# A change to a kernel

A Trainium2 kernel in Tile for eight cores. Each change is traced through the code before it is run; then its result is given, and at the end why.

## The inputs

From the reference program:

~~~python
kernel_name = 'mk_hybrid_d1_jaxref_r8_5f1b7d'
~~~

The reference program's inputs, by name, type and shape, before any split over the cores:

~~~text
L0_attn_a_x: bfloat16 [8, 512, 128]
L0_attn_a_w_qkv: bfloat16 [128, 384]
L0_attn_a_b_qkv: bfloat16 [384]
L0_attn_a_w_out: bfloat16 [128, 128]
L0_attn_a_b_out: bfloat16 [128]
L0_attn_a_ln_g: bfloat16 [128]
L0_attn_a_ln_b: bfloat16 [128]
L0_attn_b_Wq: bfloat16 [128, 128]
L0_attn_b_Wk: bfloat16 [128, 128]
L0_attn_b_Wv: bfloat16 [128, 128]
L0_attn_b_Wo: bfloat16 [128, 128]
L0_ffn_Wr: bfloat16 [8, 128]
L0_ffn_br: bfloat16 [8]
L0_ffn_W1: bfloat16 [8, 512, 128]
L0_ffn_b1: bfloat16 [8, 512]
L0_ffn_W2: bfloat16 [8, 128, 512]
L0_ffn_b2: bfloat16 [8, 128]
L0_ffn_ln_w: bfloat16 [128]
L0_ffn_ln_b: bfloat16 [128]
~~~

## The kernel

This version passes the check below.

~~~python
import numpy as np
import ml_dtypes
import concourse.bass as bass
import concourse.tile as tile
from concourse import mybir
F = mybir.dt.float32
B = mybir.dt.bfloat16
R = mybir.dt.float32r
ACT = mybir.ActivationFunctionType
ALU = mybir.AluOpType
AX = mybir.AxisListType
def input_shard_spec():
    return {"L0_attn_a_x": (("core_a", "core_b", "hbm"), None, None)}
def _consts():
    ident = np.eye(128, dtype=np.float32)
    cent = ident - 1.0 / 128.0
    blk = np.full((128, 128), -1e30, np.float32)
    for h in range(16):
        blk[8 * h:8 * h + 8, 8 * h:8 * h + 8] = 0.0
    caus = np.where(np.arange(128)[:, None] > np.arange(128)[None, :], -1e30, 0.0).astype(np.float32)
    fold = ident.copy()
    fold[:, 127] = -1.0
    fold[127, :] = 0.0
    rows = np.zeros((128, 3), np.float32)
    r = np.arange(128) % 32
    rows[:, 0] = (r == 24)
    rows[:, 1] = np.where((r >= 16) & (r < 24), -1.0, np.where(r == 24, 1.0, 0.0))
    rows[:, 2] = np.where((r >= 8) & (r < 16), -1.0, 0.0)
    return np.concatenate([ident, fold.T, caus, cent, blk, fold, rows, -ident[:, 0:8]], axis=1).astype(ml_dtypes.bfloat16)
def kernel(tc, ins, outs):
    nc = tc.nc
    V, A, G, T, S = nc.vector, nc.scalar, nc.gpsimd, nc.tensor, nc.sync
    I = {k[3:]: v for k, v in ins.items()}
    cb_d = nc.inline_tensor(_consts(), name="cb_np")
    with tc.sbuf_pool(name="per", bufs=1) as P, tc.sbuf_pool(name="wk", bufs=2) as W, \
            tc.psum_pool(name="big", bufs=2) as PB, tc.psum_pool(name="ac", bufs=1) as PA, tc.psum_pool(name="sm", bufs=1) as PS, \
            tc.psum_pool(name="half", bufs=2) as PY:
        def per(name, shape, dt):
            return P.tile(shape, dt, name=name)
        def view(t, shape):
            n = int(np.prod(shape[1:]))
            v = t[0:shape[0], 0:n]
            if len(shape) == 3:
                v = v.rearrange("p (a b) -> p a b", b=shape[2])
            return v
        def sm(shape, dt=F):
            return view(PS.tile([128, 512 if dt == F else 1024], dt, name="sm", tag="sm"), shape)
        def acc(shape):
            return view(PA.tile([128, 512], F, name="acc", tag="acc"), shape)
        def big(shape):
            return view(PB.tile([128, 1024], F, name="big", tag="big"), shape)
        def half(shape):
            return view(PY.tile([128, 512], F, name="half", tag="half"), shape)
        x = per("x", [128, 4, 128], B)
        cb = per("cb", [128, 779], B)
        wqkv = per("wqkv", [128, 384], B)
        gb = per("gb", [128, 2], B)
        brow = per("brow", [1, 512], B)
        wout = per("wout", [128, 128], B)
        w1n = per("w1n", [128, 32, 128], B)
        w1t = per("w1t", [128, 32, 128], B)
        w2t = per("w2t", [128, 4, 8, 128], B)
        wrn = per("wrn", [8, 128], B)
        brr = per("brr", [128, 8], B)
        b2p = per("b2p", [128, 128], B)
        lnwb = per("lnwb", [128, 2, 128], B)
        bw = per("bw", [128, 4, 128], B)
        row = lambda ap: ap.rearrange("(a d) -> a d", a=1)
        col = lambda ap: ap.rearrange("(p a) -> p a", a=1)
        zb = per("zb", [128, 512], B)
        G.memset(zb[:], 0.0)
        G.memset(brr[:], 0.0)
        G.memset(b2p[:], 0.0)
        S.dma_start(out=x[:], in_=I["attn_a_x"][0].rearrange("(h p b) d -> p h b d", p=128, b=2))
        A.dma_start(out=cb[:], in_=cb_d[:, :])
        A.dma_start(out=wqkv[:], in_=I["attn_a_w_qkv"][:, :])
        S.dma_start(out=gb[:, 0:1], in_=col(I["attn_a_ln_g"]))
        S.dma_start(out=gb[:, 1:2], in_=col(I["attn_a_ln_b"]))
        S.dma_start(out=brow[:, 0:384], in_=row(I["attn_a_b_qkv"]))
        S.dma_start(out=wout[:], in_=I["attn_a_w_out"][:, :])
        S.dma_start(out=brow[:, 384:512], in_=row(I["attn_a_b_out"]))
        S.dma_start_transpose(out=w1n[:].rearrange("p a b -> p (a b)"), in_=I["ffn_W1"].rearrange("e f d -> (e f) d"))
        S.dma_start(out=w1t[127:128, :, :], in_=I["ffn_b1"].rearrange("e (c p) -> (e c) p", p=128).unsqueeze(0))
        S.dma_start(out=wrn[:], in_=I["ffn_Wr"][:, :])
        S.dma_start(out=brr[127:128, :], in_=row(I["ffn_br"]))
        S.dma_start_transpose(out=w2t[:].rearrange("p c e h -> p c (e h)"), in_=I["ffn_W2"].rearrange("e h f -> (e h) f"))
        S.dma_start(out=b2p[0:8, :], in_=I["ffn_b2"][:, :])
        S.dma_start(out=lnwb[:, 0, :], in_=row(I["ffn_ln_w"]).broadcast_to([128, 128]))
        S.dma_start(out=lnwb[:, 1, :], in_=row(I["ffn_ln_b"]).broadcast_to([128, 128]))
        for i, n in enumerate(("Wq", "Wk", "Wv", "Wo")):
            S.dma_start(out=bw[:, i, :], in_=I["attn_b_" + n][:, :])
        identb, unfoldb, causb = cb[:, 0:128], cb[:, 128:256], cb[:, 256:384]
        centb, blkb, foldb = cb[:, 384:512], cb[:, 512:640], cb[:, 640:768]
        ident = per("ident", [128, 128], F)
        foldr = per("foldr", [128, 128], R)
        rows = per("rows", [128, 3], F)
        ones_row = per("ones_row", [1, 128], B)
        mhalf = per("mhalf", [128, 8], F)
        dum = per("dum", [128, 8], F)
        cwpad = per("cwpad", [128, 4, 128], B)
        vx = per("vx", [128, 4, 16, 9], B)
        wqP = per("wqP", [128, 512], R)
        wkP = per("wkP", [128, 512], R)
        wvt = per("wvt", [128, 128], R)
        wot = per("wot", [128, 128], B)
        wrt = per("wrt", [128, 8], R)
        xhb = [per("xhb%d" % h, [128, 256], B) for h in range(2)]
        xhr = [per("xhr%d" % h, [128, 256], R) for h in range(2)]
        xaT = per("xaT", [128, 512], R)
        kp = per("kp", [128, 4, 512], B)
        qs = per("qs", [128, 4, 512], B)
        x1 = per("x1", [128, 4, 128], F)
        x2 = [per("x2%d" % h, [128, 2, 128], F) for h in range(2)]
        x3 = [per("x3%d" % h, [128, 2, 128], F) for h in range(2)]
        x4 = [per("x4%d" % h, [128, 2, 128], B) for h in range(2)]
        every = [per("every%d" % h, [128, 8, 256], B) for h in range(2)]
        E = mybir.EngineType
        def rsqrt(out, in_):
            G.tensor_tensor(out=out, in0=in_, in1=mhalf[:, 0:in_.shape[1]], op=ALU.pow)
        class Stats:
            def __init__(self, blocks, eps, nm):
                n = len(blocks)
                st = W.tile([128, n, 6], F, name="st_" + nm, tag="st")
                self.ag = ag = W.tile([128, n, 2], F, name="ag_" + nm, tag="ag")
                ve = W.tile([128, n], F, name="ve_" + nm, tag="ve")
                self.rs = W.tile([128, n], F, name="rs_" + nm, tag="rs")
                for i, b in enumerate(blocks):
                    V.bn_stats(out=st[:, i, :], in_=b)
                for i in range(n):
                    V.bn_aggr(out=ag[:, i, :], in_=st[:, i, :])
                V.tensor_scalar(out=ve[:], in0=ag[:, :, 1], scalar1=eps, scalar2=None, op0=ALU.add)
                rsqrt(self.rs[:], ve[:])
        class Norm:
            def __init__(self, nm, xs):
                self.nm, self.xs = nm, xs
            def a(self):
                self.s = Stats([self.xs[:, b, :] for b in range(2)], 1e-5, self.nm)
            def b(self, eng=V):
                self.xh = W.tile([128, 2, 128], F, name="xh_" + self.nm, tag="xh")
                for b in range(2):
                    eng.tensor_scalar(out=self.xh[:, b, :], in0=self.xs[:, b, :], scalar1=self.s.ag[:, b, 0:1], scalar2=self.s.rs[:, b:b + 1],
                                    op0=ALU.subtract, op1=ALU.mult)
            def c(self):
                self.xp = sm([128, 256])
                for b in range(2):
                    T.transpose(self.xp[:, 128 * b:128 * b + 128], self.xh[:, b, :], ident[:])
        with tc.manual_schedule(engines={E.PE, E.Activation, E.DVE, E.Pool}):
            V.memset(mhalf[:], -0.5)
            V.memset(ones_row[:], 1.0)
            A.activation(dum[:], mhalf[:], ACT.Exp)
            for h in range(2):
                V.tensor_scalar(out=xhr[h][96:128, :], in0=zb[96:128, 0:256], scalar1=1.0, scalar2=None, op0=ALU.add)
                G.memset(xhb[h][96:128, :], 1.0)
            G.memset(cwpad[:], 0.0)
            wu = big([128, 1024])
            for k in range(8):
                T.matmul(wu[:, 512 * (k % 2):512 * (k % 2) + 512], lhsT=zb[:, 0:128], rhs=zb[:], start=True, stop=True)
            st = per("st_x", [128, 4, 6], F)
            ag = per("ag_x", [128, 4, 2], F)
            for b in range(4):
                V.bn_stats(out=st[:, b, :], in_=x[:, b, :])
            for b in range(4):
                V.bn_aggr(out=ag[:, b, :], in_=st[:, b, :])
            v2 = per("v2", [128, 8], F)
            V.tensor_scalar(out=v2[:, 0:4], in0=ag[:, :, 1], scalar1=1.0 + 1e-5, scalar2=1e-10, op0=ALU.mult, op1=ALU.add)
            r2 = per("r2", [128, 8], F)
            rsqrt(r2[:, 0:4], v2[:, 0:4])
            V.tensor_scalar(out=v2[:, 4:8], in0=ag[:, :, 1], scalar1=1e-5, scalar2=None, op0=ALU.add)
            rsqrt(r2[:, 4:8], v2[:, 4:8])
            xTp = sm([128, 512], B)
            for b in range(4):
                T.transpose(xTp[:, 128 * b:128 * b + 128], x[:, b, :], identb)
            xT = per("xT", [128, 512], B)
            gf = per("gf", [128, 2], F)
            V.tensor_copy(gf[:], gb[:])
            gc = per("gc", [128, 128], F)
            V.tensor_scalar(out=gc[:], in0=centb, scalar1=gf[:, 0:1], scalar2=None, op0=ALU.mult)
            wf = per("wf", [128, 384], F)
            A.copy(wf[:], wqkv[:])
            kvp = big([128, 2, 512])
            T.matmul(kvp[:, 0, 0:256], lhsT=gc[:], rhs=wf[:, 128:384], start=True, stop=True)
            cbp = kvp[:, 1, 0:256]
            T.matmul(cbp, lhsT=gb[:, 1:2].broadcast_to([128, 128]), rhs=wqkv[:, 128:384], start=True, stop=False)
            T.matmul(cbp, lhsT=ones_row[:], rhs=brow[:, 128:384], start=False, stop=True)
            A.copy(xT[:], xTp)
            wkv = per("wkv", [128, 2, 256], B)
            A.copy(wkv[:, 0, :], kvp[:, 0, 0:256])
            V.tensor_tensor(out=wkv[:, 1, :], in0=kvp[:, 0, 0:256], in1=wkv[:, 0, :], op=ALU.subtract)
            ckv = per("ckv", [128, 256], F)
            A.copy(ckv[:], cbp)
            aqp = sm([128, 129])
            T.matmul(aqp[:, 0:128], lhsT=wf[:, 0:128], rhs=gc[:], start=True, stop=True)
            T.matmul(aqp[:, 128:129], lhsT=wqkv[:, 0:128], rhs=gb[:, 1:2], start=True, stop=False)
            T.matmul(aqp[:, 128:129], lhsT=brow[:, 0:128], rhs=ones_row[:, 0:1], start=False, stop=True)
            aq = per("aq", [128, 130], F)
            A.copy(aq[:, 0:129], aqp)
            woutf = per("woutf", [128, 128], F)
            A.copy(woutf[:], wout[:])
            V.tensor_copy(ident[:], identb)
            kv = per("kv", [128, 4, 256], F)
            kvb = big([128, 4, 256])
            for k in range(2):
                for b in range(4):
                    T.matmul(kvb[:, b, :], lhsT=xT[:, 128 * b:128 * b + 128], rhs=wkv[:, k, :], start=k == 0 and b % 2 == 0, stop=k == 1, skip_group_check=True)
            for b in range(4):
                V.scalar_tensor_tensor(out=kv[:, b, :], in0=kvb[:, b, :], scalar=r2[:, b:b + 1], in1=ckv[:], op0=ALU.mult, op1=ALU.add)
            ktv = acc([128, 128])
            for b in range(4):
                T.matmul(ktv, lhsT=kv[:, b, 0:128], rhs=kv[:, b, 128:256], start=b == 0, stop=b == 3)
            def w1_prep(q):
                wp = big([128, 8, 128])
                for k in range(2):
                    T.matmul(wp[:, 4 * k:4 * k + 4, :], lhsT=unfoldb, rhs=w1n[:, 8 * q + 4 * k:8 * q + 4 * k + 4, :], start=True, stop=True)
                A.copy(w1t[0:127, 8 * q:8 * q + 8, :], wp[0:127])
            w1_prep(0)
            w1_prep(1)
            sk = per("sk", [128, 128], F)
            V.tensor_tensor(out=sk[:], in0=ktv, in1=blkb, op=ALU.add)
            nmx = per("nmx", [128, 3], F)
            V.tensor_reduce(out=nmx[:, 0:1], in_=sk[:], axis=AX.X, op=ALU.max, negate=True)
            xx = per("xx", [128, 4, 128], F)
            for b in range(2):
                V.tensor_scalar(out=xx[:, b, :], in0=x[:, b, :], scalar1=ag[:, b, 0:1], scalar2=r2[:, 4 + b:5 + b], op0=ALU.subtract, op1=ALU.mult)
            G.tensor_tensor(out=xx[:, 0:2], in0=xx[:, 0:2], in1=x[:, 0:2], op=ALU.add)
            A.activation(sk[:], sk[:], ACT.Exp, bias=nmx[:, 0:1], accum_out=nmx[:, 1:2])
            V.reciprocal(nmx[:, 2:3], nmx[:, 1:2])
            V.tensor_scalar(out=sk[:], in0=sk[:], scalar1=nmx[:, 2:3], scalar2=None, op0=ALU.mult)
            w1_prep(2)
            atp = sm([128, 129])
            T.matmul(atp, lhsT=sk[:], rhs=aq[:, 0:129], start=True, stop=True)
            for b in range(2, 4):
                V.tensor_scalar(out=xx[:, b, :], in0=x[:, b, :], scalar1=ag[:, b, 0:1], scalar2=r2[:, 4 + b:5 + b], op0=ALU.subtract, op1=ALU.mult)
            G.tensor_tensor(out=xx[:, 2:4], in0=xx[:, 2:4], in1=x[:, 2:4], op=ALU.add)
            at = per("at", [128, 129], F)
            V.tensor_copy(at[:], atp)
            mcp = big([128, 2, 512])
            mp, cyp = mcp[:, 0, 0:128], mcp[:, 1, 0:128]
            T.matmul(mp, lhsT=at[:, 0:128], rhs=woutf[:], start=True, stop=True)
            T.matmul(cyp, lhsT=at[:, 128:129].broadcast_to([128, 128]), rhs=woutf[:], start=True, stop=False)
            T.matmul(cyp, lhsT=ones_row[:], rhs=brow[:, 384:512], start=False, stop=True)
            mh = per("mh", [128, 2, 128], B)
            A.copy(mh[:, 0, :], mp)
            V.tensor_tensor(out=mh[:, 1, :], in0=mp, in1=mh[:, 0, :], op=ALU.subtract)
            cy = per("cy", [128, 128], F)
            A.copy(cy[:], cyp)
            ypp = sm([128, 4, 128])
            for b in range(4):
                for k in range(2):
                    T.matmul(ypp[:, b, :], lhsT=xT[:, 128 * b:128 * b + 128], rhs=mh[:, k, :], start=k == 0, stop=k == 1)
            wrp = acc([128, 8])
            T.matmul(wrp, lhsT=wrn[:], rhs=identb[0:8, 0:8], start=True, stop=False)
            T.matmul(wrp, lhsT=wrn[:, 127:128].broadcast_to([8, 128]), rhs=cb[0:8, 771:779], start=False, stop=False)
            T.matmul(wrp, lhsT=identb, rhs=brr[:], start=False, stop=True)
            w1_prep(3)
            hv = lambda t, h: t[:, 2 * h:2 * h + 2, :]
            cyb = cy[:].unsqueeze(1).broadcast_to([128, 2, 128])
            G.tensor_tensor(out=xx[:, 0:2], in0=xx[:, 0:2], in1=cyb, op=ALU.add)
            V.tensor_tensor(out=xx[:, 2:4], in0=xx[:, 2:4], in1=cyb, op=ALU.add)
            class FFN:
                def __init__(f, nm, hf, xs):
                    f.nm, f.hf, f.xs = nm, hf, xs
                    f.n = Norm(nm, xs)
                def evac_b(f, on_act=False):
                    (A.copy if on_act else V.tensor_copy)(xhb[f.hf][0:127, :], f.n.xp[0:127, :])
                def evac_r(f, on_act=False):
                    (A.copy if on_act else V.tensor_copy)(xhr[f.hf][0:127, :], f.n.xp[0:127, :])
                def router_a(f):
                    f.xb = W.tile([128, 2, 128], F, name="xb_" + f.nm, tag="xb")
                    G.tensor_tensor(out=f.xb[:], in0=f.xs, in1=lnwb[:, 1, :].unsqueeze(1).broadcast_to([128, 2, 128]), op=ALU.add)
                    f.lgp = sm([128, 2, 8])
                    for b in range(2):
                        T.matmul(f.lgp[:, b, :], lhsT=xhr[f.hf][:, 128 * b:128 * b + 128], rhs=wrt[:], start=True, stop=True)
                def router_b(f):
                    f.lg = W.tile([128, 2, 8], F, name="lg_" + f.nm, tag="lg")
                    f.mx = W.tile([128, 2, 8], F, name="mx_" + f.nm, tag="mx")
                    f.dd = W.tile([128, 3, 2], F, name="dd_" + f.nm, tag="dd")
                    f.cwa = W.tile([128, 2, 2, 8], F, name="cwa_" + f.nm, tag="cwa")
                    V.tensor_copy(f.lg[:], f.lgp)
                    for b in range(2):
                        V.max(out=f.mx[:, b, :], in_=f.lg[:, b, :])
                    V.tensor_tensor(out=f.dd[:, 0, :], in0=f.mx[:, :, 0], in1=f.mx[:, :, 1], op=ALU.subtract)
                    for k in range(2):
                        V.tensor_tensor(out=f.cwa[:, k], in0=f.lg[:], in1=f.mx[:, :, k:k + 1].broadcast_to([128, 2, 8]), op=ALU.is_ge)
                def router_c(f):
                    A.activation(f.dd[:, 1, :], f.dd[:, 0, :], ACT.Tanh, scale=0.5)
                    V.tensor_scalar(out=f.dd[:, 2, :], in0=f.dd[:, 1, :], scalar1=-0.5, scalar2=0.5, op0=ALU.mult, op1=ALU.add)
                    f.cw = W.tile([128, 2, 8], F, name="cw_" + f.nm, tag="cw")
                    for k in range(2):
                        V.tensor_tensor(out=f.cwa[:, k], in0=f.cwa[:, k], in1=f.dd[:, 1 + k, :].unsqueeze(2).broadcast_to([128, 2, 8]), op=ALU.mult)
                    V.tensor_tensor(out=f.cw[:], in0=f.cwa[:, 0], in1=f.cwa[:, 1], op=ALU.add)
                    V.tensor_copy(cwpad[:, 2 * f.hf:2 * f.hf + 2, 0:8], f.cw[:])
                def router_d(f):
                    ctp = sm([128, 256], B)
                    for b in range(2):
                        T.transpose(ctp[:, 128 * b:128 * b + 128], cwpad[:, 2 * f.hf + b, :], identb)
                    f.ct = W.tile([128, 256], B, name="ct_" + f.nm, tag="ct")
                    V.tensor_copy(f.ct[:], ctp)
                def zinit(f):
                    f.z = acc([128, 256])
                    for b in range(2):
                        o = f.z[:, 128 * b:128 * b + 128]
                        T.matmul(o, lhsT=xhr[f.hf][:, 128 * b:128 * b + 128], rhs=foldr[:], start=b == 0, stop=False, skip_group_check=True)
                        T.matmul(o, lhsT=f.ct[:, 128 * b:128 * b + 128], rhs=b2p[:], start=False, stop=False, skip_group_check=True)
                def up(f, e):
                    h = big([128, 4, 256])
                    for c in range(4):
                        T.matmul(h[:, c, :], lhsT=w1t[:, 4 * e + c, :], rhs=xhb[f.hf][:], start=True, stop=True)
                    g = W.tile([128, 4, 256], B, name="g", tag="g", bufs=3)
                    A.activation(g[:], h, ACT.Gelu)
                    return g
                def down(f, e, g):
                    y = half([128, 2, 128])
                    for b in range(2):
                        for c in range(4):
                            T.matmul(y[:, b, :], lhsT=g[:, c, 128 * b:128 * b + 128], rhs=w2t[:, c, e, :], start=c == 0, stop=c == 3)
                    ym = W.tile([128, 2, 128], B, name="ym", tag="ym", bufs=6)
                    V.tensor_tensor(out=ym[:], in0=y, in1=f.cw[:, :, e:e + 1].broadcast_to([128, 2, 128]), op=ALU.mult)
                    def zacc():
                        T.matmul(f.z, lhsT=identb, rhs=ym[:].rearrange("p a b -> p (a b)"), start=False, stop=e == 7, skip_group_check=True)
                    return zacc
                def tail_a(f):
                    f.tail_s()
                    f.tail_z()
                def tail_s(f):
                    f.s = Stats([f.z[:, 128 * b:128 * b + 128] for b in range(2)], 1e-12, f.nm + "z")
                def tail_z(f):
                    f.zt = W.tile([128, 2, 128], F, name="zt_" + f.nm, tag="zt")
                    for b in range(2):
                        V.scalar_tensor_tensor(out=f.zt[:, b, :], in0=f.z[:, 128 * b:128 * b + 128], scalar=f.s.ag[:, b, 0:1], in1=lnwb[:, 0, :],
                                               op0=ALU.subtract, op1=ALU.mult)
                def tail_b(f, xo):
                    for b in range(2):
                        V.scalar_tensor_tensor(out=xo[:, b, :], in0=f.zt[:, b, :], scalar=f.s.rs[:, b:b + 1], in1=f.xb[:, b, :], op0=ALU.mult, op1=ALU.add)
            def ffn_pair(fs, first, hooks):
                us = [(f, e) for f in fs for e in range(8)]
                gs, pend = {}, []
                def up(i):
                    if i < 16:
                        f, e = us[i]
                        gs[i] = f.up(e)
                up(0)
                for st in first:
                    st()
                up(1)
                for i, (f, e) in enumerate(us):
                    z = f.down(e, gs.pop(i))
                    if e == 4:
                        f.zinit()
                    if e == 0 or e >= 4:
                        for p in pend:
                            p()
                        pend = []
                    pend.append(z)
                    up(i + 2)
                    for st in hooks.get(i, ()):
                        st()
                for p in pend:
                    p()
            class Prep(Norm):
                def __init__(self, hf, xs):
                    super().__init__("b%d" % hf, xs)
                    self.hf = hf
                    self.hs = slice(256 * hf, 256 * hf + 256)
                def d(self):
                    V.tensor_copy(xaT[:, self.hs].rearrange("d (p b) -> d b p", b=2), self.xp.rearrange("d (b p) -> d b p", b=2))
                def strips(self, is_k, g0, gn, ps, on_act):
                    w, dst, c = (wkP, kp, 1) if is_k else (wqP, qs, 2)
                    pp = ps([128, gn, 256])
                    for k in range(gn):
                        T.matmul(pp[:, k, :], lhsT=w[:, 128 * (g0 + k):128 * (g0 + k) + 128], rhs=xaT[:, self.hs], start=True, stop=True)
                    hi = W.tile([128, 4, 256], B, name="hi", tag="hi", bufs=3)
                    (A.copy if on_act else V.tensor_copy)(hi[:, 0:gn], pp)
                    V.scalar_tensor_tensor(out=dst[:, g0:g0 + gn, self.hs], in0=hi[:, 0:gn], scalar=rows[:, c:c + 1], in1=pp, op0=ALU.mult, op1=ALU.add)
                def vals(self):
                    vp = sm([128, 2, 128])
                    for b in range(2):
                        blk = 2 * self.hf + b
                        T.matmul(vp[:, b, :], lhsT=xaT[:, 128 * blk:128 * blk + 128], rhs=wvt[:], start=True, stop=True)
                    for b in range(2):
                        A.copy(vx[:, 2 * self.hf + b, :, 0:8], vp[:, b, :].rearrange("p (h r) -> p h r", r=8))
            nu = [0]
            class Attn:
                def __init__(self, hf):
                    self.hf = hf
                def start(self):
                    self.pvt = acc([128, 288])
                    T.matmul(self.pvt, lhsT=zb[:, 0:128], rhs=zb[:, 0:288], start=True, stop=False, skip_group_check=True)
                def unit(self, blk, i):
                    nj = blk + 1
                    n = 128 * nj
                    gn = (4, 2, 1, 1)[blk]
                    g0, s0 = gn * (i // 2), 2 * (i % 2)
                    b = blk % 2
                    qb = slice(128 * blk, 128 * blk + 128)
                    nu[0] += 1
                    joint = nu[0] % 3 != 0
                    if joint:
                        t = PB.tile([128, 2, 512], F, name="big", tag="big")[:, :, 0:gn * n].rearrange("p s (g k) -> p s g k", g=gn)
                        o = [t[:, 0], t[:, 1]]
                    else:
                        o = [half([128, gn, n]), half([128, gn, n])]
                    for u in range(2):
                        T.matmul(o[u][:, :, 128 * blk:n], lhsT=causb, rhs=identb.unsqueeze(1).broadcast_to([128, gn, 128]), start=True, stop=False, skip_group_check=True)
                    for k in range(gn):
                        for u in range(2):
                            s = s0 + u
                            T.matmul(o[u][:, k, :], lhsT=qs[32 * s:32 * s + 24, g0 + k, qb], rhs=kp[32 * s:32 * s + 24, g0 + k, 0:n],
                                     start=False, stop=k == gn - 1, skip_group_check=True)
                    mn = W.tile([128, 2, 4], F, name="mn", tag="mn", bufs=6)
                    if joint:
                        V.tensor_reduce(out=mn[:, :, 0:gn], in_=t, axis=AX.X, op=ALU.max, negate=True)
                    else:
                        for u in range(2):
                            V.tensor_reduce(out=mn[:, u, 0:gn], in_=o[u], axis=AX.X, op=ALU.max, negate=True)
                    pt = W.tile([128, 1024], B, name="pt", tag="pt", bufs=6)
                    ptT = W.tile([128, 8, 128], B, name="ptT", tag="ptT", bufs=7)
                    pv = pt[:, 0:2 * gn * n].rearrange("p (s g k) -> p s g k", s=2, g=gn)
                    for u in range(2):
                        for k in range(gn):
                            A.activation(pv[:, u, k, :], o[u][:, k, :], ACT.Exp, bias=mn[:, u, k:k + 1])
                    S.dma_start_transpose(out=ptT[:, 0:2 * gn * nj, :], in_=pt[:, 0:2 * gn * n])
                    def prod():
                        for u in range(2):
                            for k in range(gn):
                                hh = 4 * (g0 + k) + s0 + u
                                for j in range(nj):
                                    T.matmul(self.pvt[:, 144 * b + 9 * hh:144 * b + 9 * hh + 9], lhsT=ptT[:, (u * gn + k) * nj + j, :], rhs=vx[:, j, hh, :],
                                             start=False, stop=False, skip_group_check=True)
                    return prod
                def e1(self):
                    pv3 = self.pvt.rearrange("p (h r) -> p h r", r=9)
                    rc = W.tile([128, 32], F, name="rc", tag="rc")
                    V.reciprocal(rc[:], pv3[:, :, 8])
                    self.ob = W.tile([128, 2, 128], B, name="ob", tag="ob")
                    V.tensor_tensor(out=self.ob[:].rearrange("p a (h r) -> p (a h) r", r=8), in0=pv3[:, :, 0:8], in1=rc[:].unsqueeze(2).broadcast_to([128, 32, 8]), op=ALU.mult)
                def e2(self):
                    self.otp = sm([128, 256], B)
                    for b in range(2):
                        T.transpose(self.otp[:, 128 * b:128 * b + 128], self.ob[:, b, :], identb)
                def e3(self):
                    self.ot = W.tile([128, 256], B, name="ot", tag="ot")
                    V.tensor_copy(self.ot[:], self.otp)
                def e4(self):
                    ov = self.ot[:].rearrange("d (p b) -> d b p", b=2)
                    self.yp = sm([128, 2, 128])
                    for b in range(2):
                        T.matmul(self.yp[:, b, :], lhsT=ov[:, b, :], rhs=wot[:], start=True, stop=True)
                def e5(self):
                    V.tensor_tensor(out=x3[self.hf][:], in0=self.yp, in1=x2[self.hf][:], op=ALU.add)
            def fill(n):
                o = sm([128, 512])
                for k in range(n):
                    T.matmul(o, lhsT=identb, rhs=w1n[:, 0:4, :], start=True, stop=True)
            def attn_w_prep():
                bwp = sm([128, 512], B)
                for i in range(4):
                    T.transpose(bwp[:, 128 * i:128 * i + 128], bw[:, i, :], identb)
                for w, c, k in ((wqP, 0, float(8 ** -0.5)), (wkP, 128, 1.0)):
                    V.tensor_scalar(out=w[:].rearrange("p (h t r) -> p h t r", t=4, r=8)[:, :, 0:3, :],
                                    in0=bwp[:, c:c + 128].rearrange("p (h r) -> p h r", r=8).unsqueeze(2).broadcast_to([128, 16, 3, 8]),
                                    scalar1=k, scalar2=None, op0=ALU.mult)
                V.tensor_copy(wvt[:], bwp[:, 256:384])
                V.tensor_copy(wot[:], bwp[:, 384:512])
            def send(h):
                with tc.collective(replica_groups=[list(range(8))], shared_outs=[every[h][:]], sems=1) as cc:
                    (recv,) = cc.sems
                    cc.remote_dma_broadcast_einops(every[h][:], x4[h][:].rearrange("p a b -> p (a b)"), remote_sem=recv, repeat="R p f -> S p R f")
                    cc.wait_inc(recv, 16, acquire=[every[h][:]])
                S.dma_start(out=outs[0].rearrange("r (h p b) d -> h p r (b d)", p=128, b=2)[h], in_=every[h][:])
            f0, f1 = FFN("f0", 0, hv(x1, 0)), FFN("f1", 1, hv(x1, 1))
            for b in range(2):
                V.scalar_tensor_tensor(out=x1[:, b, :], in0=ypp[:, b, :], scalar=r2[:, b:b + 1], in1=xx[:, b, :], op0=ALU.mult, op1=ALU.add)
            f0.n.a()
            for b in range(2, 4):
                V.scalar_tensor_tensor(out=x1[:, b, :], in0=ypp[:, b, :], scalar=r2[:, b:b + 1], in1=xx[:, b, :], op0=ALU.mult, op1=ALU.add)
            V.tensor_copy(wrt[:], wrp)
            f0.n.b()
            f1.n.a()
            f0.n.c()
            f0.evac_b(True)
            f0.evac_r(True)
            V.tensor_copy(foldr[:], foldb)
            f1.n.b()
            def consts():
                V.tensor_scalar(out=wqP[:], in0=zb[:], scalar1=1.0, scalar2=None, op0=ALU.mult)
                V.tensor_scalar(out=wkP[:], in0=zb[:], scalar1=1.0, scalar2=None, op0=ALU.mult)
                V.tensor_copy(rows[:], cb[:, 768:771])
                V.memset(vx[:], 1.0)
            p0, p1 = Prep(0, x2[0]), Prep(1, x2[1])
            ffn_pair([f0, f1], [f0.router_a, f0.router_b, f0.router_c], {
                0: [f1.n.c, f1.evac_b, lambda: f1.evac_r(True)],
                1: [f0.router_d],
                2: [f1.router_a, f1.router_b],
                3: [f1.router_c],
                4: [consts],
                5: [f1.router_d],
                6: [attn_w_prep],
                8: [f0.tail_a],
                9: [lambda: f0.tail_b(x2[0]), p0.a],
                10: [p0.b],
                11: [p0.c, p0.d],
                12: [lambda: p0.strips(True, 0, 2, sm, False)],
                13: [lambda: p0.strips(False, 0, 2, half, True)],
                14: [lambda: p0.strips(True, 2, 2, sm, False)],
                15: [lambda: p0.strips(False, 2, 2, half, True)],
            })
            a0, a1 = Attn(0), Attn(1)
            g0, g1 = FFN("g0", 0, x3[0][:]), FFN("g1", 1, x3[1][:])
            prods = []
            def U(blk, i):
                prods.append((a0 if blk < 2 else a1).unit(blk, i))
                if len(prods) > 5:
                    prods.pop(0)()
            def pop(n):
                for _ in range(min(n, len(prods))):
                    prods.pop(0)()
            def flush():
                while prods:
                    prods.pop(0)()
            f1.tail_a()
            p0.vals()
            U(0, 0)
            f1.tail_b(x2[1])
            p1.a()
            U(0, 1)
            a0.start()
            p1.b()
            U(1, 0)
            p1.c()
            p1.d()
            U(1, 1)
            p1.strips(True, 0, 4, big, True)
            U(1, 2)
            p1.strips(False, 0, 4, big, True)
            U(1, 3)
            p1.vals()
            U(2, 0)
            U(2, 1)
            U(2, 2)
            U(2, 3)
            U(2, 4)
            a0.e1()
            a1.start()
            U(2, 5)
            a0.e2()
            a0.e3()
            U(2, 6)
            a0.e4()
            a0.e5()
            U(2, 7)
            g0.n.a()
            U(3, 0)
            g0.n.b()
            U(3, 1)
            g0.n.c()
            U(3, 2)
            g0.evac_b()
            g0.evac_r()
            U(3, 3)
            g0.router_a()
            U(3, 4)
            g0.router_b()
            for i in range(5, 8):
                U(3, i)
            g0.router_c()
            fill(6)
            ffn_pair([g0, g1], [], {
                0: [lambda: pop(3)],
                1: [flush, a1.e1, g0.router_d],
                2: [a1.e2, a1.e3],
                3: [a1.e4, a1.e5, g1.n.a],
                4: [g1.n.b],
                5: [g1.n.c, g1.evac_b, lambda: g1.evac_r(True)],
                6: [g1.router_a, g1.router_b],
                7: [g1.router_c],
                9: [g0.tail_s, g1.router_d],
                10: [g0.tail_z],
                11: [lambda: g0.tail_b(x4[0][:]), lambda: send(0)],
            })
            g1.tail_a()
            g1.tail_b(x4[1][:])
            send(1)
~~~

## The check

Each version is built for the chip and then run in the instruction-level simulator with its race detector on. The run must end, and the outputs must be finite and agree with the reference within bounds. A version can fail by a data race, a semaphore race, a deadlock, NaN or inf, wrong values, a read of memory that it has not written, or a refusal by the build. The simulator fills memory that was never written with NaN and refuses most reads of bytes that still belong to an earlier tile. Tile gives a tile its slot at its first write; tiles of one tag take their slots in the order in which the code first writes them, while other ready work may be reordered; a deadlock over slots is found when the kernel is built.

## Change 1, to the kernel above

~~~diff
--- before.py
+++ after.py
@@ -331,7 +331,7 @@
                 def tail_b(f, xo):
                     for b in range(2):
                         V.scalar_tensor_tensor(out=xo[:, b, :], in0=f.zt[:, b, :], scalar=f.s.rs[:, b:b + 1], in1=f.xb[:, b, :], op0=ALU.mult, op1=ALU.add)
-            def ffn_pair(fs, first, hooks):
+            def ffn_pair(fs, first, hooks, warm=0):
                 us = [(f, e) for f in fs for e in range(8)]
                 gs, pend = {}, []
                 def up(i):
@@ -342,6 +342,8 @@
                 for st in first:
                     st()
                 up(1)
+                if warm:
+                    fill(warm)
                 for i, (f, e) in enumerate(us):
                     z = f.down(e, gs.pop(i))
                     if e == 4:
@@ -412,6 +414,15 @@
                     else:
                         for u in range(2):
                             V.tensor_reduce(out=mn[:, u, 0:gn], in_=o[u], axis=AX.X, op=ALU.max, negate=True)
+                    def soft():
+                        self.soft(blk, i, o, mn)
+                    return soft
+                def soft(self, blk, i, o, mn):
+                    nj = blk + 1
+                    n = 128 * nj
+                    gn = (4, 2, 1, 1)[blk]
+                    g0, s0 = gn * (i // 2), 2 * (i % 2)
+                    b = blk % 2
                     pt = W.tile([128, 1024], B, name="pt", tag="pt", bufs=6)
                     ptT = W.tile([128, 8, 128], B, name="ptT", tag="ptT", bufs=7)
                     pv = pt[:, 0:2 * gn * n].rearrange("p (s g k) -> p s g k", s=2, g=gn)
@@ -426,7 +437,7 @@
                                 for j in range(nj):
                                     T.matmul(self.pvt[:, 144 * b + 9 * hh:144 * b + 9 * hh + 9], lhsT=ptT[:, (u * gn + k) * nj + j, :], rhs=vx[:, j, hh, :],
                                              start=False, stop=False, skip_group_check=True)
-                    return prod
+                    prods.append(prod)
                 def e1(self):
                     pv3 = self.pvt.rearrange("p (h r) -> p h r", r=9)
                     rc = W.tile([128, 32], F, name="rc", tag="rc")
@@ -447,8 +458,8 @@
                         T.matmul(self.yp[:, b, :], lhsT=ov[:, b, :], rhs=wot[:], start=True, stop=True)
                 def e5(self):
                     V.tensor_tensor(out=x3[self.hf][:], in0=self.yp, in1=x2[self.hf][:], op=ALU.add)
-            def fill(n):
-                o = sm([128, 512])
+            def fill(n, ps=sm):
+                o = ps([128, 512])
                 for k in range(n):
                     T.matmul(o, lhsT=identb, rhs=w1n[:, 0:4, :], start=True, stop=True)
             def attn_w_prep():
@@ -476,6 +487,7 @@
             V.tensor_copy(wrt[:], wrp)
             f0.n.b()
             f1.n.a()
+            fill(4, half)
             f0.n.c()
             f0.evac_b(True)
             f0.evac_r(True)
@@ -500,16 +512,18 @@
                 10: [p0.b],
                 11: [p0.c, p0.d],
                 12: [lambda: p0.strips(True, 0, 2, sm, False)],
-                13: [lambda: p0.strips(False, 0, 2, half, True)],
-                14: [lambda: p0.strips(True, 2, 2, sm, False)],
-                15: [lambda: p0.strips(False, 2, 2, half, True)],
-            })
+                14: [lambda: p0.strips(False, 0, 2, sm, False)],
+            }, 2)
             a0, a1 = Attn(0), Attn(1)
             g0, g1 = FFN("g0", 0, x3[0][:]), FFN("g1", 1, x3[1][:])
-            prods = []
-            def U(blk, i):
-                prods.append((a0 if blk < 2 else a1).unit(blk, i))
-                if len(prods) > 5:
+            prods, softs = [], []
+            def U(blk, i, *misc):
+                softs.append((a0 if blk < 2 else a1).unit(blk, i))
+                for m in misc:
+                    m()
+                if len(softs) > 1:
+                    softs.pop(0)()
+                if len(prods) > 4:
                     prods.pop(0)()
             def pop(n):
                 for _ in range(min(n, len(prods))):
@@ -517,51 +531,30 @@
             def flush():
                 while prods:
                     prods.pop(0)()
-            f1.tail_a()
-            p0.vals()
-            U(0, 0)
-            f1.tail_b(x2[1])
-            p1.a()
-            U(0, 1)
-            a0.start()
-            p1.b()
-            U(1, 0)
-            p1.c()
-            p1.d()
-            U(1, 1)
-            p1.strips(True, 0, 4, big, True)
-            U(1, 2)
-            p1.strips(False, 0, 4, big, True)
-            U(1, 3)
-            p1.vals()
-            U(2, 0)
-            U(2, 1)
+            st = lambda p, k, g: (lambda: p.strips(k, g, 2, sm, True))
+            U(1, 0, st(p0, True, 2), f1.tail_a)
+            U(1, 1, st(p0, False, 2), lambda: f1.tail_b(x2[1]), p1.a)
+            U(1, 2, a0.start, p1.b)
+            U(1, 3, p1.c, p1.d)
+            U(0, 0, st(p1, True, 0), p0.vals)
+            U(0, 1, st(p1, False, 0))
+            U(2, 0, st(p1, True, 2))
+            U(2, 1, st(p1, False, 2))
             U(2, 2)
-            U(2, 3)
+            U(2, 3, p1.vals)
             U(2, 4)
             a0.e1()
             a1.start()
             U(2, 5)
-            a0.e2()
-            a0.e3()
-            U(2, 6)
-            a0.e4()
-            a0.e5()
-            U(2, 7)
-            g0.n.a()
-            U(3, 0)
-            g0.n.b()
-            U(3, 1)
-            g0.n.c()
-            U(3, 2)
-            g0.evac_b()
-            g0.evac_r()
-            U(3, 3)
-            g0.router_a()
-            U(3, 4)
-            g0.router_b()
-            for i in range(5, 8):
+            U(2, 6, a0.e2, a0.e3)
+            U(2, 7, a0.e4, a0.e5)
+            U(3, 0, g0.n.a)
+            U(3, 1, g0.n.b)
+            U(3, 2, g0.n.c, g0.evac_b, g0.evac_r)
+            U(3, 3, g0.router_a, g0.router_b)
+            for i in range(4, 8):
                 U(3, i)
+            softs.pop(0)()
             g0.router_c()
             fill(6)
             ffn_pair([g0, g1], [], {
@@ -576,7 +569,7 @@
                 9: [g0.tail_s, g1.router_d],
                 10: [g0.tail_z],
                 11: [lambda: g0.tail_b(x4[0][:]), lambda: send(0)],
-            })
+            }, 2)
             g1.tail_a()
             g1.tail_b(x4[1][:])
             send(1)
~~~

### Trace

1. Hunks in order.
 - `ffn_pair` gains `warm=0`, and after `up(1)` runs `fill(warm)`: tag `sm`, one bank.
 - `Attn.unit` now ends after the max-reduce and returns a closure. A new method `soft` holds Exp, the transpose DMA and the `prod` definition, and appends to `prods`. Tags `big`, `half`, `mn`, `pt`, `ptT`.
 - `fill(n, ps=sm)` takes a pool function; `fill(4, half)` goes in before `f0.n.c()`.
 - In the first `ffn_pair`, hooks 13 and 15 go, and hook 14 becomes query strips 0-1 in `sm`. `warm` is 2.
 - `U` gains `*misc`, a one-unit delay through `softs`, and a limit of 4 on `prods`.
 - The unit order is rewritten: block 1, block 0, block 2, block 3, with strips in pairs through `sm`. One `softs.pop(0)()` follows the last unit.
 - The second `ffn_pair` gets `warm=2`.

2. Names. `soft` reads `prods`, a local of `kernel` assigned before the first `U`, so the closure cell is filled. The method recomputes `nj`, `n`, `gn`, `g0`, `s0`, and receives `o` and `mn`. `t` is not used there. `st` is rebound to a lambda, but the tile `st_x` was last read by `bn_aggr` far earlier, and `Stats` and `ffn_pair` have their own local `st`. `fill` is defined before either `ffn_pair` call and before `fill(4, half)`; `sm`, its default, is defined at the top. No name is unbound.

3. `fill(4, half)`. Output is [128,512] fp32, exactly 2048 bytes, one bank. Operands are `identb` and `w1n[:, 0:4, :]`, both bf16 and both written by DMA earlier in the code. Each matmul has `start=True, stop=True`, and nobody reads the tile. Can the unread tile hold a slot? The release depends on its accessors, which are just four matmuls on the same queue; the later `y = half(...)` can take the slot after them. PSUM sums to big 4 + acc 1 + sm 1 + half 2 = 8 banks, unchanged.

4. `fill(2)` inside `ffn_pair`. The single `sm` slot previously holds `f0.lgp`, read by `V.tensor_copy(f.lg[:], f.lgp)` in `router_b`, part of `first`, hence earlier in the code. PE waits on a DVE instruction that needs only earlier PE work, so there is no cycle. In the second call the preceding `sm` tile is the one of `fill(6)`, without readers, and `g0.lgp` was copied at U(3,3). The next `sm` writer in each pair comes from a hook. Closed.

5. Are the strips ready when a unit reads them? Hook 12 writes `kp` groups 0-1 for columns 0:256 and hook 14 writes `qs` groups 0-1.
 - U(1,0) and U(1,1): gn=2, g0=0, queries 128:256, keys 0:256. Both are covered.
 - U(1,0) misc writes `kp` groups 2-3; U(1,1) misc writes `qs` groups 2-3. U(1,2), U(1,3) have g0=2 and come after.
 - U(0,0), U(0,1): gn=4, all groups, after both.
 - Half 1: `f1.tail_b` and `p1.a` at U(1,1), `p1.b` at U(1,2), `p1.c`, `p1.d` at U(1,3), strips 0-1 at U(0,0) and U(0,1). U(2,0) to U(2,3) have g0 0 or 1. Strips 2-3 come with U(2,0) and U(2,1); U(2,4) is the first with g0=2.
 Every read follows its write in the code, and Tile tracks the dependency.

6. Does the deferred `soft` keep score tiles too long? Units number 1 to 22; those divisible by 3 take two `half` tiles, others one `big`.
 - Unit 1 takes big slot 0, unit 2 slot 1, then soft 1 is issued.
 - Unit 3 takes both halves; soft 2 follows.
 - Unit 4 needs slot 0: Exp of soft 1 was issued at unit 2. Unit 5 needs slot 1: soft 2 was issued at unit 3.
 - Unit 6 needs the halves of unit 3: soft 3 was issued at unit 4.
 - Unit 7 reuses the slot of unit 4, whose soft came at unit 5.
 - Unit 22 is `big`; the trailing pop issues its soft before `ffn_pair` calls `up(0)` and `up(1)`.
 The misc calls no longer use `big` or `half`. At most two units are open, and each slot wait looks back to instructions earlier on every queue.

7. Suspicion: does `a0.e1` read `pvt` before all six products of blocks 0 and 1? At unit k, soft k-1 appends. `prods` first reaches 5 at unit 6 and pops product 1; afterwards unit k pops product k-5. U(2,4) is unit 11, popping product 6, which is U(0,1), the last of `a0`. Then `a0.e1()` runs. `prods` holds products 7-10, all of `a1`. The next pop is at U(2,5), after `a1.start()`, so `self.pvt` of `a1` exists. The count is exact, with no slack, and it holds.

8. First use of `a0.pvt`: product 1 at unit 6, `a0.start` in the misc of U(1,2), unit 3. Its `acc` slot held `f1.z`, last read in `f1.tail_a` at U(1,0). `vx` blocks 0 and 1 come from `p0.vals` at unit 5, before product 1. `vx` block 2 comes from `p1.vals` at U(2,3), before product 7 at unit 12. The zero matmul with `start=True` clears the bank and writes all 288 columns; the products then add. The Trainium skill's PSUM page says a matmul without the first flag accumulates where the bit is set, so the order of blocks does not matter.

9. The end: after unit 22 four products remain, the trailing soft makes five. Hook 0 pops 3, hook 1 flushes 2, then `a1.e1`. `g0.zinit` takes `acc` at i=4, later. `ptT` has 7 slots against at most 5 products outstanding; `pt` has 6 and is freed by the transpose DMA; `mn` has 6 against two open. Nothing waits forward.

10. The single `sm` slot among the misc calls: strips finish with the `V.scalar_tensor_tensor` of the same call; U(0,0) runs strips, then `p0.vals`; U(1,3) runs `c` then `d`; U(2,6) `e2`, `e3`; U(2,7) `e4`, `e5`; U(3,2) `c` with both evacuations; U(3,3) `router_a`, `router_b`. Each group consumes its tile before the next first write. ACT and DVE both read the strip bank, and Tile's same-bank tracking orders them.

11. Rotating SBUF tags. Stats order is f0z, b0, f1z, b1, g0: `p0.b` reads b0 at hook 10, before b1 is written; `f1.tail_b` reads f1z's `rs` just before `p1.a`; g0 follows at U(3,0). `xh` for g0 comes after `p1.c`. `xb` of f0 is freed at hook 9. `hi` has three slots, each consumed in its call. `x3[0]` is written by `a0.e5` at U(2,7), read from U(3,0) on. Shapes and dtypes of strips in `sm` are 2×256 fp32, one bank.

12. Weighing: no fault came up. The riskiest access is `a0.e1` reading `pvt` after a shifted product queue; `if len(prods) > 4` together with unit 11 popping product 6 closes it. The next riskiest is the two-deep `big` rotation, closed by `if len(softs) > 1: softs.pop(0)()`. Values are computed by the same arithmetic, only reordered. The forecast is a pass.

Verdict before the run: it passes the check (chance of passing: 91 in 100).

### Result

The version passed the check.

## Why change 1 passed

A near version read memory that it had not written, or went out of bounds:

~~~text
concourse.bass_interp.WorkerFailure: Worker process crashed during simulation: 1 (exit code 1), 2 (exit code 1), 3 (exit code 1), 4 (exit code 1), 5 (exit code 1), 6 (exit code 1), 7 (exit code 1), 8 (exit code 1)
Worker 1 raised RuntimeError: Attempt to read data for sbuf tensor qs_169 (id: 40) accessed memory that's uninitialized
(The other workers' errors are in this exception's `raised`, and on stderr.)
~~~

From that version to this one:

~~~diff
--- before.py
+++ after.py
@@ -533,13 +533,13 @@
                     prods.pop(0)()
             st = lambda p, k, g: (lambda: p.strips(k, g, 2, sm, True))
-            U(1, 0, f1.tail_a, a0.start)
-            U(1, 1, st(p0, True, 2), lambda: f1.tail_b(x2[1]))
-            U(1, 2, st(p0, False, 2), p1.a)
-            U(1, 3, p0.vals, p1.b)
-            U(0, 0, p1.c, p1.d)
-            U(0, 1, st(p1, True, 0))
-            U(2, 0, st(p1, False, 0))
-            U(2, 1, st(p1, True, 2))
-            U(2, 2, st(p1, False, 2))
+            U(1, 0, st(p0, True, 2), f1.tail_a)
+            U(1, 1, st(p0, False, 2), lambda: f1.tail_b(x2[1]), p1.a)
+            U(1, 2, a0.start, p1.b)
+            U(1, 3, p1.c, p1.d)
+            U(0, 0, st(p1, True, 0), p0.vals)
+            U(0, 1, st(p1, False, 0))
+            U(2, 0, st(p1, True, 2))
+            U(2, 1, st(p1, False, 2))
+            U(2, 2)
             U(2, 3, p1.vals)
             U(2, 4)
~~~

The easiest break was the moved strips. `U` calls `unit` first and only then `for m in misc: m()`, so strips listed in a call come too late for that call's own unit. `unit` reads `qs[32 * s:32 * s + 24, g0 + k, qb]` and the matching `kp`.

In this version each strip is written in time:
- Groups 0-1 of half 0 come from hooks 12 and 14. U(1,0) and U(1,1) use only these.
- `st(p0, False, 2)` stands in U(1,1), ahead of U(1,2), whose g0 is 2.
- `st(p1, False, 0)` stands in U(0,1), ahead of U(2,0).
- The half-1 strips of groups 2-3 end at U(2,1), ahead of U(2,4).

The near version had `U(1, 2, st(p0, False, 2), p1.a)`: unit (1,2) read `qs` groups 2-3, columns 128:256, before any write. `U(2, 0, st(p1, False, 0))` repeated the error for group 0, columns 256:384. Its message says `qs_169` was read uninitialized. It names no instruction; the first of these two is the likely one. The matching `kp` strips were one call earlier, which fits `qs` alone being named.

The rule comes from the code's order in `U` and the check's refusal of unwritten reads.

On a chip. No chip run of this version is shown, and a pass in the simulator leaves that open.

The trace in hindsight. Step 5 decided the case: it puts every strip before the unit that reads it, which is where the near version broke. Step 12 ranks the `a0.e1` product count and the `big` rotation as riskiest instead; both closures recount correctly (unit 11 pops product 6; unit 4 takes the `big` slot of unit 1, whose Exp was issued at unit 2, and unit 5 that of unit 2, whose Exp was issued at unit 3). The pass settles, for the simulator only, the unread `half` fill and the `sm` sharing. No step rested on left-out lines.

To carry over. When a software-pipelined schedule attaches producers to calls that run them after the call's own consumer, list for each consumer its groups and columns, and check that their writers sit in an earlier call.
